# A change to a kernel

A Trainium2 kernel in Tile for eight cores. Each change is traced through the code before it is run; then its result is given, and at the end why.

## The reference

~~~python
import numpy as np
import jax
import jax.numpy as jnp
def _softmax(x, axis=-1):
    return jax.nn.softmax(x, axis=axis)
def _gelu(x):
    return jax.nn.gelu(x, approximate=True)
def _silu(x):
    return jax.nn.silu(x)
def _sigmoid(x):
    return jax.nn.sigmoid(x)
def _layernorm(x, axis=-1, eps=1e-05):
    m = jnp.mean(x, axis=axis, keepdims=True)
    v = jnp.var(x, axis=axis, keepdims=True)
    return (x - m) / jnp.sqrt(v + eps)
def _scatter_add(tgt, idx, src, axis=0):
    return tgt.at[idx].add(src)
def _segment_sum(src, seg, n):
    return jax.ops.segment_sum(src, seg, n)
kernel_name = 'mk_xattn_ffn_d1_seqx_r4_d457e2'
def setup_float32(seed: int=0):
    np.random.seed(seed)
    _w = jnp.asarray
    def _rec_inputs():
        import jax
        import jax.numpy as jnp
        _rk = jax.random.key(0)
        x = 7.22e-05 + 1 * jax.random.normal(jax.random.fold_in(_rk, 1), (4, 512, 512), jnp.float32)
        _lenS = 512 - jax.random.randint(jax.random.fold_in(_rk, 7), (4,), 0, max(1, 512 // 4) + 1, jnp.int32)
        _lenS2 = 512 - jax.random.randint(jax.random.fold_in(_rk, 8), (4,), 0, max(1, 512 // 4) + 1, jnp.int32)
        _ctx_1024P = jax.random.normal(jax.random.fold_in(_rk, 11), (4, 16, 256), jnp.float32)
        _ctx_1024c = jax.random.dirichlet(jax.random.fold_in(_rk, 511), 0.3 * jnp.ones((16,), jnp.float32), (4, 512))
        _ctx_1024t = jnp.einsum('bsk,bkd->bsd', _ctx_1024c, _ctx_1024P)
        _ctx_1024t = _ctx_1024t * jax.lax.rsqrt(jnp.mean(jnp.square(_ctx_1024t)) + 1e-12) * 0.953939
        ctx_1024 = 2.81802e-05 + 1.00001 * (_ctx_1024t + 0.3 * jax.random.normal(jax.random.fold_in(_rk, 611), (4, 512, 256), jnp.float32))
        return (x, ctx_1024)
    x, ctx_1024 = _rec_inputs()
    def _L0_xattn_setup():
        import jax, jax.numpy as jnp
        import numpy as np
        key = jax.random.key(0)
        ks = jax.random.split(key, 6)
        B, L, N, C, D = (8, 128, 512, 256, 128)
        return {'teacher_logits': jax.random.normal(ks[0], (B, L, N), dtype=jnp.float32), 'teacher_features': jax.random.normal(ks[1], (B, N, C), dtype=jnp.float32), 'Wq': jax.random.normal(ks[2], (D, C), dtype=jnp.float32) * (1.0 / np.sqrt(C)), 'bq': jnp.zeros((D,), dtype=jnp.float32), 'Wk': jax.random.normal(ks[3], (D, C), dtype=jnp.float32) * (1.0 / np.sqrt(C)), 'bk': jnp.zeros((D,), dtype=jnp.float32)}
    _L0_xattn_all = _L0_xattn_setup()
    _L0_xattn_in = {k: v for k, v in _L0_xattn_all.items() if k in ('Wq', 'bq', 'Wk', 'bk')}
    del _L0_xattn_all
    def _L0_ffn_setup():
        import jax, jax.numpy as jnp
        import numpy as np
        B, S, H = (2, 256, 512)
        E, K = (8, 2)
        I = 352
        IS = 1408
        WSCALE = 0.02
        key = jax.random.key(0)
        ks = jax.random.split(key, 9)
        f32 = jnp.float32
        return {'hidden_states': jax.random.normal(ks[0], (B, S, H), dtype=f32), 'gate_w': jax.random.normal(ks[1], (E, H), dtype=f32) * WSCALE, 'w_gate': jax.random.normal(ks[2], (E, H, I), dtype=f32) * WSCALE, 'w_up': jax.random.normal(ks[3], (E, H, I), dtype=f32) * WSCALE, 'w_down': jax.random.normal(ks[4], (E, I, H), dtype=f32) * WSCALE, 'sw_gate': jax.random.normal(ks[5], (H, IS), dtype=f32) * WSCALE, 'sw_up': jax.random.normal(ks[6], (H, IS), dtype=f32) * WSCALE, 'sw_down': jax.random.normal(ks[7], (IS, H), dtype=f32) * WSCALE, 'shared_gate_w': jax.random.normal(ks[8], (H, 1), dtype=f32) * WSCALE}
    _L0_ffn_all = _L0_ffn_setup()
    _L0_ffn_in = {k: v for k, v in _L0_ffn_all.items() if k in ('gate_w', 'w_gate', 'w_up', 'w_down', 'sw_gate', 'sw_up', 'sw_down', 'shared_gate_w')}
    del _L0_ffn_all
    return {'x': x, 'ctx_1024': ctx_1024, 'L0_xattn_Wq': _L0_xattn_in['Wq'], 'L0_xattn_bq': _L0_xattn_in['bq'], 'L0_xattn_Wk': _L0_xattn_in['Wk'], 'L0_xattn_bk': _L0_xattn_in['bk'], 'L0_ffn_gate_w': _L0_ffn_in['gate_w'], 'L0_ffn_w_gate': _L0_ffn_in['w_gate'], 'L0_ffn_w_up': _L0_ffn_in['w_up'], 'L0_ffn_w_down': _L0_ffn_in['w_down'], 'L0_ffn_sw_gate': _L0_ffn_in['sw_gate'], 'L0_ffn_sw_up': _L0_ffn_in['sw_up'], 'L0_ffn_sw_down': _L0_ffn_in['sw_down'], 'L0_ffn_shared_gate_w': _L0_ffn_in['shared_gate_w']}
def reference_float32(x, ctx_1024, L0_xattn_Wq, L0_xattn_bq, L0_xattn_Wk, L0_xattn_bk, L0_ffn_gate_w, L0_ffn_w_gate, L0_ffn_w_up, L0_ffn_w_down, L0_ffn_sw_gate, L0_ffn_sw_up, L0_ffn_sw_down, L0_ffn_shared_gate_w):
    import jax
    import jax.numpy as jnp
    def _L0_xattn_ref(teacher_logits, teacher_features, Wq, bq, Wk, bk):
        import jax, jax.numpy as jnp
        import numpy as np
        query = jnp.einsum('bnc,dc->bnd', teacher_features, Wq) + bq
        key = jnp.einsum('bnc,dc->bnd', teacher_features, Wk) + bk
        energy = jnp.einsum('bnd,bmd->bnm', query, key)
        attention = jax.nn.softmax(energy, axis=-1)
        x_m = jnp.einsum('bln,bmn->blm', teacher_logits, attention)
        return x_m
    def _L0_ffn_ref(hidden_states, gate_w, w_gate, w_up, w_down, sw_gate, sw_up, sw_down, shared_gate_w):
        import jax, jax.numpy as jnp
        import numpy as np
        B, S, H = (2, 256, 512)
        E, K = (8, 2)
        I = 352
        IS = 1408
        WSCALE = 0.02
        x = hidden_states
        logits = jnp.einsum('bsh,eh->bse', x, gate_w)
        probs = jax.nn.softmax(logits, axis=-1)
        top_w, top_i = jax.lax.top_k(probs, K)
        top_w = top_w / jnp.sum(top_w, axis=-1, keepdims=True)
        onehot = jax.nn.one_hot(top_i, E, dtype=x.dtype)
        combine = jnp.einsum('bsk,bske->bse', top_w, onehot)
        g = jnp.einsum('bsh,ehi->besi', x, w_gate)
        u = jnp.einsum('bsh,ehi->besi', x, w_up)
        h = jax.nn.silu(g) * u
        expert_out = jnp.einsum('besi,eih->besh', h, w_down)
        moe_out = jnp.einsum('besh,bse->bsh', expert_out, combine)
        sh = jax.nn.silu(x @ sw_gate) * (x @ sw_up)
        shared_out = sh @ sw_down
        shared_gate = jax.nn.sigmoid(x @ shared_gate_w)
        return moe_out + shared_out * shared_gate
    x = x + _L0_xattn_ref(_layernorm(x, axis=-1), ctx_1024, L0_xattn_Wq, L0_xattn_bq, L0_xattn_Wk, L0_xattn_bk)
    x = x + _L0_ffn_ref(_layernorm(x, axis=-1), L0_ffn_gate_w, L0_ffn_w_gate, L0_ffn_w_up, L0_ffn_w_down, L0_ffn_sw_gate, L0_ffn_sw_up, L0_ffn_sw_down, L0_ffn_shared_gate_w)
    return x
_drawn_inputs = setup_float32
def setup_float32(seed=0):
    import zlib
    import numpy as np
    out = dict(_drawn_inputs(seed))
    spreads = {'L0_xattn_bq': (0.0, 0.1), 'L0_xattn_bk': (0.0, 0.8)}
    factors = {'L0_ffn_gate_w': 2.869, 'L0_ffn_shared_gate_w': 7.884}
    for name, (base, spread) in spreads.items():
        noise = np.random.default_rng([zlib.crc32(name.encode()), seed]).standard_normal(out[name].shape)
        drawn = base * np.exp(spread * noise) if base else spread * noise
        out[name] = jnp.asarray(drawn.astype(out[name].dtype))
    for name, factor in factors.items():
        out[name] = (out[name] * factor).astype(out[name].dtype)
    return out
def setup_inputs():
    return {k: jnp.asarray(v).astype(jnp.bfloat16) for k, v in setup_float32(0).items()}
def reference(**inputs):
    out = reference_float32(**{k: v.astype(jnp.float32) for k, v in inputs.items()})
    return jax.tree.map(lambda v: v.astype(jnp.bfloat16), out)
~~~

## The kernel

This version passes the check below.

~~~python
import concourse.bass as bass
import concourse.tile as tile
from concourse import mybir
from concourse.masks import make_identity, make_upper_triangular
from concourse.libnrt import PhysicalAddress
from concourse.replica_groups import get_dma_mask_from_physical, logical_to_physical_core_id
BF = mybir.dt.bfloat16
F32 = mybir.dt.float32
I32 = mybir.dt.int32
ACT = mybir.ActivationFunctionType
ALU = mybir.AluOpType
AX = mybir.AxisListType
ET = mybir.EngineType
CAP = 56
CAP2 = 92
def input_shard_spec():
    ab = ("core_a", "core_b")
    return {
        "x": (ab, "hbm", None),
        "ctx_1024": (ab, None, None),
    }
def kernel(tc, ins, outs):
    nc = tc.nc
    E, I, H, IS, L = 8, 352, 512, 1408, 256
    W, C2 = CAP, CAP2
    x, ctx = ins["x"], ins["ctx_1024"]
    out = outs[0]
    ICH = [(0, 128), (128, 128), (256, 96)]
    with (
        tc.sbuf_pool(name="const", bufs=1) as cp,
        tc.sbuf_pool(name="wts", bufs=1) as wp,
        tc.sbuf_pool(name="work", bufs=1) as kp,
        tc.psum_pool(name="ps", bufs=2) as ps,
        tc.psum_pool(name="psb", bufs=4) as psb,
        tc.psum_pool(name="pso", bufs=1) as pso,
    ):
        ctx_sb = cp.tile([128, 4, 256], BF, name="ctx_sb")
        wqk = cp.tile([128, 2, 256], BF, name="wqk")
        x_sb = cp.tile([128, 2, H], BF, name="x_sb")
        bqk = cp.tile([128, 2], BF, name="bqk")
        gw_sb = cp.tile([9, H], BF, name="gw_sb")
        swg = wp.tile([128, 4, IS], BF, name="swg")
        swu = wp.tile([128, 4, IS], BF, name="swu")
        swd = wp.tile([128, 11, H], BF, name="swd")
        wg = wp.tile([128, E, 4, I], BF, name="wg")
        wu = wp.tile([128, E, 4, I], BF, name="wu")
        wd = wp.tile([128, E, 3, H], BF, name="wd")
        ident = cp.tile([128, 128], BF, name="ident")
        tri = cp.tile([128, 128], BF, name="tri")
        iota = [cp.tile([128, E, 64], BF, name=f"iota{t}") for t in range(2)]
        two = cp.tile([128, 128], BF, name="two")
        ones = cp.tile([128, 1], BF, name="ones")
        bqk_f = cp.tile([128, 2], F32, name="bqk_f")
        nhalf = cp.tile([128, 2], F32, name="nhalf")
        phalf = cp.tile([128, 2], F32, name="phalf")
        scr = cp.tile([128, 1], F32, name="scr")
        wz = cp.tile([128, 128], BF, name="wz")
        ctxT = cp.tile([128, 2, 512], BF, name="ctxT")
        wT = cp.tile([128, 4, 128], BF, name="wT")
        kT = cp.tile([128, 512], BF, name="kT")
        qT = cp.tile([128, 512], BF, name="qT")
        xT = [cp.tile([128, 4, 128], BF, name=f"xT{t}") for t in range(2)]
        dgx = [[cp.tile([128, 128], BF, name=f"dgx{t}{i}") for i in range(2)] for t in range(2)]
        aT = [cp.tile([128, 4, 128], BF, name=f"aT{j}") for j in range(4)]
        x2 = [cp.tile([128, H], F32, name=f"x2_{t}") for t in range(2)]
        x2n = [cp.tile([128, H], BF, name=f"x2n{t}") for t in range(2)]
        x2T = cp.tile([128, 4, L], BF, name="x2T")
        gwT = cp.tile([128, 4, 9], BF, name="gwT")
        selh = [cp.tile([128, 9], BF, name=f"selh{t}") for t in range(2)]
        comb = [cp.tile([128, 9, 1], F32, name=f"comb{t}") for t in range(2)]
        cov = [cp.tile([128, E], BF, name=f"cov{t}") for t in range(2)]
        flag = cp.tile([1, 1 + E], I32, name="flag")
        P = [cp.tile([128, E, 64], BF, name=f"P{t}") for t in range(2)]
        Pw = [cp.tile([128, 4, 2, 64], BF, name=f"Pw{t}") for t in range(2)]
        PT = [cp.tile([128, 4, 128], BF, name=f"PT{t}") for t in range(2)]
        xg = [cp.tile([128, E * C2], BF, name=f"xg{k}") for k in range(4)]
        hT = cp.tile([128, E, 3, 2, 64], BF, name="hT")
        Y = [[cp.tile([128, H], BF, name=f"Y{t}_{q}") for q in range(4)] for t in range(2)]
        hs = [cp.tile([128, L], BF, name=f"hs{c}") for c in range(11)]
        u = [cp.tile([128, H], F32, name=f"u{t}") for t in range(2)]
        pieces = [(0, 0, 256), (0, 256, H), (1, 0, 256), (1, 256, H)]
        recv = [cp.tile([128, 8, c1 - c0], BF, name=f"recv{i}") for i, (t, c0, c1) in enumerate(pieces)]
        y = [r[:, 0, :] for r in recv]
        def tps(srcs, rows=128, pool=None, name="p_b"):
            if pool is None:
                pt = ps.tile([128, len(srcs), 128], BF, name="pt", tag="tp")
            else:
                pt = pool.tile([128, len(srcs), 128], BF, name=name)
            for i, s in enumerate(srcs):
                nc.tensor.transpose(pt[:, i, :rows], s, ident[:rows, :rows])
            return pt[:, :, :rows]
        def warm(n, pool):
            w = ps.tile([128, 128], F32, name="pt", tag="tp") if pool is ps else pool.tile([128, 128], F32, name="acc0")
            for _ in range(n):
                nc.tensor.matmul(w[:], wz[:], wz[:], start=True, stop=True)
        with tc.manual_schedule(engines={ET.PE, ET.DVE, ET.Activation, ET.Pool, ET.SP}):
            nc.sync.dma_start(out=ctx_sb[:], in_=ctx[0].rearrange("(j p) c -> p j c", p=128))
            nc.sync.dma_start(out=wqk[:, 0, :], in_=ins["L0_xattn_Wq"][:, :])
            nc.sync.dma_start(out=wqk[:, 1, :], in_=ins["L0_xattn_Wk"][:, :])
            nc.sync.dma_start(out=x_sb[:], in_=x[0].rearrange("(t p) h -> p t h", p=128))
            nc.sync.dma_start(out=bqk[:, 0:1], in_=ins["L0_xattn_bq"].rearrange("(p o) -> p o", o=1))
            nc.sync.dma_start(out=bqk[:, 1:2], in_=ins["L0_xattn_bk"].rearrange("(p o) -> p o", o=1))
            nc.sync.dma_start(out=gw_sb[0:8, :], in_=ins["L0_ffn_gate_w"][:, :])
            nc.sync.dma_start(out=gw_sb[8:9, :], in_=ins["L0_ffn_shared_gate_w"].rearrange("h o -> o h"))
            sg_v = ins["L0_ffn_sw_gate"].rearrange("(k p) i -> p k i", p=128)
            su_v = ins["L0_ffn_sw_up"].rearrange("(k p) i -> p k i", p=128)
            for c0, c1 in ((0, 640), (640, IS)):
                nc.sync.dma_start(out=swg[:, :, c0:c1], in_=sg_v[:, :, c0:c1])
                nc.sync.dma_start(out=swu[:, :, c0:c1], in_=su_v[:, :, c0:c1])
            for e in range(E):
                nc.sync.dma_start(out=wg[:, e], in_=ins["L0_ffn_w_gate"][e].rearrange("(k p) i -> p k i", p=128))
                nc.sync.dma_start(out=wu[:, e], in_=ins["L0_ffn_w_up"][e].rearrange("(k p) i -> p k i", p=128))
                nc.sync.dma_start(out=wd[:, e, 0:2, :], in_=ins["L0_ffn_w_down"][e, 0:256].rearrange("(k p) h -> p k h", p=128))
                if e % 2 == 0:
                    nc.sync.dma_start(out=wd[0:96, e:e + 2, 2, :], in_=ins["L0_ffn_w_down"][e:e + 2, 256:352].rearrange("e p h -> p e h"))
            nc.sync.dma_start(out=swd[:], in_=ins["L0_ffn_sw_down"].rearrange("(k p) h -> p k h", p=128))
            nc.vector.memset(wz[:], 0.0)
            make_identity(nc, ident[:])
            nc.gpsimd.memset(nhalf[:], -0.5)
            nc.vector.memset(phalf[:], 0.5)
            nc.vector.memset(scr[:], 0.0)
            nc.vector.memset(ones[:], 1.0)
            nc.vector.memset(two[:], 2.0)
            for t in range(2):
                nc.vector.memset(selh[t][:, 8:9], 0.5)
            nc.scalar.activation(scr[:], scr[:], ACT.Exp)
            make_upper_triangular(nc, tri[:], val=2.0, diag=False)
            for t in range(2):
                nc.gpsimd.iota(iota[t][:], pattern=[[0, E], [1 - 2 * t, 64]], base=-256 + t * (W - 1), channel_multiplier=0,
                               allow_small_or_imprecise_dtypes=True)
                nc.gpsimd.memset(P[t][:, :, W:64], 0.0)
            nc.gpsimd.memset(hT[:], 0.0)
            warm(22, pso)
            def ctx_t(h):
                return tps([ctx_sb[:, j, c * 128:(c + 1) * 128] for c in range(2) for j in (2 * h, 2 * h + 1)])
            def ctx_out(h, copy, p):
                copy(ctxT[:, :, h * 256:h * 256 + 256].rearrange("p c (j q) -> p c j q", j=2), p.rearrange("p (c j) q -> p c j q", c=2))
            def w_t(w):
                p = tps([wqk[:, w, c * 128:(c + 1) * 128] for c in range(2)], pool=psb)
                nc.vector.tensor_copy(wT[:, 2 * w:2 * w + 2, :], p)
            ctx_out(0, nc.scalar.copy, ctx_t(0))
            w_t(1)
            ctx_out(1, nc.vector.tensor_copy, ctx_t(1))
            w_t(0)
            sm = kp.tile([128, 2], F32, name="sm")
            sqo = kp.tile([128, 512], BF, name="sqo")
            nc.scalar.activation(sqo[:], x_sb[:, 0, :], ACT.Identity, accum_out=sm[:, 0:1])
            nc.scalar.activation(sqo[:], x_sb[:, 0, :], ACT.Square, accum_out=sm[:, 1:2])
            nc.vector.tensor_copy(bqk_f[:], bqk[:])
            pk = psb.tile([128, 512], F32, name="p_b")
            pq0 = psb.tile([128, 512], F32, name="p_b")
            pq = psb.tile([128, 512], F32, name="p_b")
            for h in range(2):
                hsl = slice(h * 256, h * 256 + 256)
                for c in range(2):
                    nc.tensor.matmul(pk[:, hsl], wT[:, 2 + c, :], ctxT[:, c, hsl], start=(c == 0), stop=(c == 1))
            for p, lo, hi in ((pq0, 0, 128), (pq, 128, 512)):
                for c in range(2):
                    nc.tensor.matmul(p[:, lo:hi], wT[:, c, :], ctxT[:, c, lo:hi], start=(c == 0), stop=(c == 1))
            nc.scalar.activation(kT[:], pk[:], ACT.Identity, bias=bqk_f[:, 1:2])
            mv1 = [kp.tile([128, 2], F32, name=f"mva{t}") for t in range(2)]
            ve1 = kp.tile([128, 2], F32, name="ve1")
            sd1 = kp.tile([128, 2], F32, name="sd1")
            rs1 = kp.tile([128, 2], F32, name="rs1")
            sdh = kp.tile([128, 2], BF, name="sdh")
            sdl = kp.tile([128, 2], F32, name="sdl")
            nm1 = kp.tile([128, 2], F32, name="nm1")
            sta = kp.tile([128, 6], F32, name="sta")
            nc.vector.tensor_scalar_mul(nm1[:, 0:1], sm[:, 0:1], -1.0 / H)
            nc.vector.tensor_scalar_mul(mv1[0][:, 0:1], sm[:, 0:1], 1.0 / H)
            nc.vector.tensor_scalar(mv1[0][:, 1:2], sm[:, 1:2], 1.0 / H, 1e-5, ALU.mult, ALU.add)
            nc.vector.tensor_scalar_add(qT[:, 0:128], pq0[:, 0:128], bqk_f[:, 0:1])
            nc.vector.scalar_tensor_tensor(ve1[:, 0:1], mv1[0][:, 0:1], nm1[:, 0:1], mv1[0][:, 1:2], ALU.mult, ALU.add)
            nc.vector.bn_stats(sta[:], x_sb[:, 1, :])
            def std1(t):
                ts = slice(t, t + 1)
                nc.gpsimd.tensor_tensor(sd1[:, ts], ve1[:, ts], phalf[:, 0:1], ALU.pow)
                nc.gpsimd.tensor_copy(sdh[:, ts], sd1[:, ts])
                nc.gpsimd.tensor_sub(sdl[:, ts], sd1[:, ts], sdh[:, ts])
                nc.gpsimd.tensor_scalar_mul(dgx[t][0][:], ident[:], sd1[:, ts])
                nc.gpsimd.tensor_scalar_mul(dgx[t][1][:], ident[:], sdl[:, ts])
            std1(0)
            pxT = [tps([x_sb[:, t, k * 128:(k + 1) * 128] for k in range(4)], pool=(None, pso)[t], name="acc1") for t in range(2)]
            nc.scalar.activation(qT[:, 128:512], pq[:, 128:512], ACT.Identity, bias=bqk_f[:, 0:1])
            nc.scalar.copy(xT[0][:], pxT[0])
            sc = []
            for j in range(4):
                p = psb.tile([128, 512], F32, name="p_b")
                nc.tensor.matmul(p[:], qT[:, j * 128:(j + 1) * 128], kT[:], start=True, stop=True)
                sc.append(p)
            pg = tps([gw_sb[:, k * 128:(k + 1) * 128] for k in range(4)], rows=9)
            ex = [kp.tile([128, 512], BF, name=f"ex{j}") for j in range(4)]
            zs = [kp.tile([128, 1], F32, name=f"z{j}") for j in range(4)]
            dgs = [kp.tile([128, 128], BF, name=f"dg{j}") for j in range(4)]
            nms = [kp.tile([128, 1], F32, name=f"nmx{j}") for j in range(4)]
            def rowmax(j):
                nc.vector.reduce_max(nms[j][:], sc[j][:], axis=AX.X, negate=True)
                nc.scalar.activation(ex[j][:], sc[j][:], ACT.Exp, bias=nms[j][:], accum_out=zs[j][:])
            rz = [kp.tile([128, 1], F32, name=f"rz{j}") for j in range(4)]
            def recip(j):
                nc.vector.reciprocal(rz[j][:], zs[j][:])
            def diag(j):
                nc.vector.tensor_scalar_mul(dgs[j][:], ident[:], rz[j][:])
            pa = [None] * 4
            def a_t(j):
                if j == 3:
                    pa[3] = [pa3a, pa3b]
                    ph = pa[3]
                else:
                    pa[j] = ps.tile([128, 4, 128], F32, name="pt", tag="tp") if j else pa0
                    ph = [pa[j][:, 0:2, :], pa[j][:, 2:4, :]]
                for k in range(4):
                    nc.tensor.matmul(ph[k // 2][:, k % 2, :], ex[j][:, k * 128:(k + 1) * 128], dgs[j][:], start=True, stop=True)
            pa0 = psb.tile([128, 4, 128], F32, name="p_b")
            pa3a = psb.tile([128, 2, 128], F32, name="p_b")
            at01 = psb.tile([128, 2, 128], F32, name="p_b")
            pa3b = psb.tile([128, 2, 128], F32, name="p_b")
            at = [[None, None], [None, None]]
            def fl(t, h):
                return at[t][h][:].rearrange("p j q -> p (j q)")
            def at_x(t, h, pool):
                at[t][h] = at01 if (t, h) == (0, 1) else pool.tile([128, 2, 128], F32, name=f"acc{t}" if pool is pso else "p_b")
                for i in range(2):
                    nc.tensor.matmul(fl(t, h), dgx[t][i][:], x_sb[:, t, h * 256:h * 256 + 256], start=(i == 0), stop=False)
            def attn(j, t):
                for k in range(4):
                    nc.tensor.matmul(at[t][j // 2][:, j % 2, :], xT[t][:, k, :], aT[j][:, k, :], start=False, stop=(j % 2 == 1 and k == 3))
            sts = [kp.tile([128, 2, 6], F32, name=f"stb{t}") for t in range(2)]
            mvb = kp.tile([128, 2, 2], F32, name="mvb")
            ve5 = kp.tile([128, 2], F32, name="ve5")
            veb = kp.tile([128, 2], F32, name="veb")
            rsb = kp.tile([128, 2], F32, name="rsb")
            nmr = kp.tile([128, 2], F32, name="nmr")
            def x2_stats(t, h):
                nc.vector.bn_stats(sts[t][:, h, :], fl(t, h))
            def x2_copy(t, h):
                nc.scalar.activation(x2[t][:, h * 256:h * 256 + 256], fl(t, h), ACT.Identity,
                                     bias=nm1[:, t:t + 1], scale=rs1[:, t:t + 1])
            def x2_rstd(t):
                nc.vector.bn_aggr(mvb[:, t, :], sts[t][:])
                nc.gpsimd.tensor_tensor(veb[:, t:t + 1], mvb[:, t, 1:2], ve5[:, t:t + 1], ALU.add)
                nc.gpsimd.tensor_tensor(rsb[:, t:t + 1], veb[:, t:t + 1], nhalf[:, 0:1], ALU.pow)
            rowmax(0)
            nc.vector.bn_aggr(mv1[1][:], sta[:])
            rowmax(1)
            nc.vector.tensor_scalar_add(ve1[:, 1:2], mv1[1][:, 1:2], 1e-5)
            rowmax(2)
            std1(1)
            nc.gpsimd.tensor_tensor(rs1[:], ve1[:], nhalf[:], ALU.pow)
            rowmax(3)
            recip(0)
            recip(1)
            at_x(0, 0, pso)
            at_x(0, 1, psb)
            nc.vector.tensor_copy(gwT[:], pg)
            diag(0)
            a_t(0)
            diag(1)
            a_t(1)
            recip(2)
            diag(2)
            a_t(2)
            recip(3)
            nc.scalar.copy(aT[0][:], pa[0][:])
            diag(3)
            a_t(3)
            attn(0, 0)
            nc.vector.tensor_copy(aT[1][:], pa[1][:])
            nc.scalar.copy(aT[2][:], pa[2][:])
            nc.vector.tensor_copy(aT[3][:, 2:4, :], pa[3][1][:])
            nc.scalar.copy(aT[3][:, 0:2, :], pa[3][0][:])
            nc.scalar.activation(scr[:], scr[:], ACT.Silu)
            nc.vector.tensor_copy(xT[1][:], pxT[1])
            for j in range(1, 4):
                attn(j, 0)
            at_x(1, 0, pso)
            at_x(1, 1, psb)
            for j in range(4):
                attn(j, 1)
            x2c = [kp.tile([128, H], BF, name=f"x2c{t}") for t in range(2)]
            dg2 = [kp.tile([128, 128], BF, name=f"dgr{t}") for t in range(2)]
            def x2_scale(t):
                nc.vector.tensor_scalar_mul(dg2[t][:], ident[:], rsb[:, t:t + 1])
            def x2_neg(t):
                nc.vector.tensor_scalar_mul(nmr[:, t:t + 1], mvb[:, t, 0:1], -1.0)
            def x2_cent(t, h):
                nc.scalar.activation(x2c[t][:, h * 256:h * 256 + 256], fl(t, h), ACT.Identity, bias=nmr[:, t:t + 1])
            x2_stats(0, 0)
            nc.vector.tensor_scalar_mul(ve5[:], ve1[:], 1e-5)
            x2_stats(0, 1)
            x2_rstd(0)
            x2_neg(0)
            for t in range(2):
                nc.vector.scalar_tensor_tensor(nm1[:, t:t + 1], mv1[t][:, 0:1], -1.0, rs1[:, t:t + 1], ALU.mult, ALU.mult)
            x2_cent(0, 0)
            x2_cent(0, 1)
            x2_copy(0, 1)
            x2_stats(1, 0)
            x2_scale(0)
            x2_stats(1, 1)
            x2_rstd(1)
            x2_neg(1)
            warm(4, ps)
            def gu_sh(c, p, t0, t1):
                for w, M in enumerate((swg, swu)):
                    for k in range(4):
                        nc.tensor.matmul(p[:, w, t0:t1], M[:, k, c * 128:(c + 1) * 128], x2T[:, k, t0:t1],
                                         start=(k == 0), stop=(k == 3))
            def act_sh(c, p):
                s = kp.tile([128, L], BF, name="s_g", bufs=4)
                nc.scalar.activation(s[:], p[:, 0, :], ACT.Silu)
                nc.vector.tensor_mul(hs[c][:], s[:], p[:, 1, :])
            thp, m8s = [], []
            def router_a(t):
                p = ps.tile([128, 9], F32, name="pt", tag="tp")
                for k in range(4):
                    nc.tensor.matmul(p[:], x2T[:, k, t * 128:(t + 1) * 128], gwT[:, k, :], start=(k == 0), stop=(k == 3))
                m8 = kp.tile([128, 8], F32, name=f"m8{t}")
                nc.vector.max(m8[:], p[:, 0:8])
                nc.vector.tensor_scalar(selh[t][:, 0:8], p[:, 0:8], m8[:, 1:2], 0.5, ALU.is_ge, ALU.mult)
                nb = kp.tile([128, 1], F32, name=f"nb{t}")
                nc.vector.tensor_scalar(nb[:], m8[:, 0:1], m8[:, 1:2], -0.5, ALU.add, ALU.mult)
                th = kp.tile([128, 9], F32, name=f"th{t}")
                nc.scalar.activation(th[:, 0:8], p[:, 0:8], ACT.Tanh, bias=nb[:])
                nc.scalar.activation(th[:, 8:9], p[:, 8:9], ACT.Tanh, scale=0.5)
                thp.append(th)
            def router_b(t):
                pos = ps.tile([128, 2, E], F32, name="pt", tag="tp")
                nc.tensor.matmul(pos[:, 0, :], tri[:], selh[t][:, 0:8], start=True, stop=True)
                sel = selh[t][:, 0:8]
                if t == 1:
                    nc.tensor.matmul(pos[:, 1, :], tri[:], selh[1][:, 0:8], start=True, stop=False)
                    nc.tensor.matmul(pos[:, 1, :], two[:], selh[0][:, 0:8], start=False, stop=True)
                    selk = kp.tile([128, E], BF, name="selk")
                    nc.vector.scalar_tensor_tensor(selk[:], pos[:, 1, :], C2 - 0.5, sel, ALU.is_lt, ALU.mult)
                    sel = selk[:]
                pm = kp.tile([128, E, 1], BF, name=f"pm{t}")
                nc.vector.scalar_tensor_tensor(pm[:, :, 0], sel, -512.0, pos[:, 0, :], ALU.mult, ALU.add)
                nc.vector.tensor_tensor(P[t][:, :, 0:W], iota[t][:, :, 0:W], pm[:].broadcast_to([128, E, W]), ALU.is_equal)
                nc.vector.scalar_tensor_tensor(comb[t][:, :, 0], thp[t][:], 1.0, selh[t][:], ALU.add, ALU.mult)
                if t == 1:
                    late = kp.tile([128, E], F32, name="late")
                    nc.vector.tensor_scalar(late[:], pos[:, 1, :], C2 - 0.5, None, ALU.is_ge)
                    nc.vector.scalar_tensor_tensor(late[:], pos[:, 0, :], W - 0.5, late[:], ALU.is_ge, ALU.max)
                    nc.gpsimd.tensor_mul(cov[1][:], late[:], comb[1][:, 0:8, 0])
                else:
                    nc.vector.scalar_tensor_tensor(cov[0][:], pos[:, 0, :], W - 0.5, comb[0][:, 0:8, 0], ALU.is_ge, ALU.mult)
            pc = [psb.tile([128, 2, L], F32, name="p_b") for _ in range(3)]
            def x2_t(t):
                for h in range(2):
                    p = ps.tile([128, 2, 128], F32, name="pt", tag="tp")
                    for k in range(2):
                        nc.tensor.matmul(p[:, k, :], x2c[t][:, (2 * h + k) * 128:(2 * h + k + 1) * 128], dg2[t][:], start=True, stop=True)
                    (nc.scalar.copy if h else nc.vector.tensor_copy)(x2T[:, 2 * h:2 * h + 2, t * 128:(t + 1) * 128], p[:])
            x2_t(0)
            nc.vector.tensor_scalar(x2c[1][:, 0:256], fl(1, 0), mvb[:, 1, 0:1], None, ALU.subtract)
            x2_cent(1, 1)
            x2_copy(1, 1)
            x2_scale(1)
            router_a(0)
            gu_sh(0, pc[0], 0, 128)
            gu_sh(1, pc[1], 0, 128)
            x2_t(1)
            gu_sh(2, pc[2], 0, 128)
            router_a(1)
            for t in range(2):
                nc.gpsimd.tensor_scalar_mul(x2n[t][:], x2c[t][:], rsb[:, t:t + 1])
            gu_sh(0, pc[0], 128, L)
            act_sh(0, pc[0])
            gu_sh(1, pc[1], 128, L)
            act_sh(1, pc[1])
            router_b(0)
            gu_sh(2, pc[2], 128, L)
            act_sh(2, pc[2])
            def shared_gu(c):
                p = psb.tile([128, 2, L], F32, name="p_b")
                gu_sh(c, p, 0, L)
                act_sh(c, p)
            shared_gu(3)
            router_b(1)
            shared_gu(4)
            for t in range(2):
                pw4 = P[t][:].rearrange("p (q r) s -> p q r s", r=2)
                cb4 = comb[t][:, 0:8, :].rearrange("p (q r) o -> p q r o", r=2)
                for r in range(2):
                    nc.gpsimd.tensor_mul(Pw[t][:, :, r ^ t, :], pw4[:, :, r, :], cb4[:, :, r, :].broadcast_to([128, 4, 64]))
            def gather(f, k):
                p = psb.tile([128, 4, C2], F32, name="p_b")
                fs = slice(4 * f, 4 * f + 4)
                for t, lo, hi in ((0, 0, W), (1, C2 - W, W), (1, W, C2)):
                    w0 = t * (C2 - W)
                    nc.tensor.matmul(p[:, :, lo:hi], x2n[t][:, k * 128:(k + 1) * 128], P[t][:, fs, lo - w0:hi - w0],
                                     start=(lo != C2 - W), stop=(t == 1))
                (nc.scalar.copy if k % 2 else nc.vector.tensor_copy)(
                    xg[k][:, f * 4 * C2:(f + 1) * 4 * C2], p[:].rearrange("p e s -> p (e s)"))
            for i, c in enumerate(range(5, 11)):
                for j in ((), (0,), (1,), (2,), (3,), (4,))[i]:
                    gather(j // 4, j % 4)
                shared_gu(c)
            def down(e):
                p = ps.tile([128, H], F32, name="pt", tag="tp")
                for i, (o, m) in enumerate(ICH):
                    nc.tensor.matmul(p[:], hT[:m, e, i, :, :].rearrange("p a s -> p (a s)"), wd[:m, e, i, :],
                                     start=(i == 0), stop=(i == 2))
                a = e % 2
                nc.scalar.copy(Y[a][e // 2][0:64, :], p[0:64, :])
                nc.vector.tensor_copy(Y[1 - a][e // 2][64:128, :], p[64:128, :])
            for e in range(E):
                for i, (o, m) in enumerate(ICH):
                    p = psb.tile([128, 2, C2], F32, name="p_b")
                    for w, M in enumerate((wg, wu)):
                        for k in range(4):
                            nc.tensor.matmul(p[:m, w, :], M[:, e, k, o:o + m], xg[k][:, e * C2:(e + 1) * C2],
                                             start=(k == 0), stop=(k == 3))
                    s = kp.tile([128, C2], BF, name="s_e", bufs=4)
                    nc.scalar.activation(s[:m], p[:m, 0, :], ACT.Silu)
                    for t in range(2):
                        w0 = t * (C2 - W)
                        nc.vector.tensor_mul(hT[:m, e, i, t ^ (e % 2), 0:W], s[:m, w0:w0 + W], p[:m, 1, w0:w0 + W])
                if e > 0:
                    down(e - 1)
                if e < 3:
                    gather(1, e + 1)
                elif e < 5:
                    x2_copy(e - 3, 0)
                elif e < 7:
                    t = e - 5
                    p = tps([Pw[t][:, q].rearrange("p r s -> p (r s)") for q in range(4)], pool=pso, name=f"acc{t}")
                    nc.vector.tensor_copy(PT[t][:], p)
                elif e == 7:
                    pf = pso.tile([1, 2, E], F32, name="acc1")
                    for t in range(2):
                        nc.tensor.matmul(pf[:, t, :], ones[:], cov[t][:], start=True, stop=True)
                    fm = kp.tile([1, 1 + E], F32, name="fm")
                    nc.vector.reduce_max(fm[:, 0:1], pf[:].rearrange("p t e -> p (t e)"), axis=AX.X)
                    nc.vector.reduce_max(fm[:, 1:1 + E], pf[:].rearrange("p t e -> p e t"), axis=AX.X)
                    nc.vector.tensor_scalar(flag[:], fm[:], 0.0, None, ALU.is_gt)
            def shared_down(i, lo, hi):
                t, c0, c1 = pieces[i]
                if lo == 0:
                    sh[i] = pso.tile([128, 256], F32, name=f"acc{i % 2}")
                for c in range(lo, hi):
                    nc.tensor.matmul(sh[i][:], hs[c][:, t * 128:(t + 1) * 128], swd[:, c, c0:c1], start=(c == 0), stop=(c == 10))
            sh = [None] * 4
            shared_down(0, 0, 3)
            down(E - 1)
            shared_down(0, 3, 11)
        fv = nc.values_load(flag[0:1, 0:1], min_val=0, max_val=1)
        with tc.If(fv != 0, preferred_fallthrough_block=False):
            with tc.For_i(0, E, 1) as e:
                fe = nc.values_load(flag[0:1, bass.ds(e + 1, 1)], min_val=0, max_val=1)
                with tc.If(fe != 0):
                    es = bass.ds(e, 1)
                    p = ps.tile([128, L], F32, name="pt", tag="tp")
                    for t in range(2):
                        nc.tensor.matmul(p[:, t * 128:(t + 1) * 128], cov[t][:, es].broadcast_to([128, 128]), ident[:],
                                         start=True, stop=True)
                    cb = kp.tile([128, L], BF, name="cb", bufs=2)
                    nc.scalar.copy(cb[:], p[:])
                    acc = [psb.tile([128, 512], F32, name="p_b") for t in range(2)]
                    for i, (o, m) in enumerate(ICH):
                        p = psb.tile([128, 2, L], F32, name="p_b")
                        for w, M in enumerate((wg, wu)):
                            for k in range(4):
                                nc.tensor.matmul(p[:m, w, :], M[:, es, k, o:o + m].rearrange("p a m -> p (a m)"), x2T[:, k, :],
                                                 start=(k == 0), stop=(k == 3))
                        s = kp.tile([128, L], BF, name="s_g", bufs=4)
                        nc.scalar.activation(s[:m], p[:m, 0, :], ACT.Silu)
                        h0 = kp.tile([128, L], BF, name="h0", bufs=2)
                        nc.vector.tensor_mul(h0[:m], s[:m], p[:m, 1, :])
                        h1 = kp.tile([128, L], BF, name="h1", bufs=2)
                        nc.vector.tensor_mul(h1[:m], h0[:m], cb[:m])
                        for t in range(2):
                            nc.tensor.matmul(acc[t][:], h1[:m, t * 128:(t + 1) * 128], wd[:m, es, i, :].rearrange("p a h -> p (a h)"),
                                             start=(i == 0), stop=(i == 2))
                    for t in range(2):
                        nc.vector.tensor_add(x2[t][:], acc[t][:], x2[t][:])
        SPLIT = [((0, 8, nc.sync),), ((0, 1, nc.scalar), (1, 8, nc.sync)),
                 ((0, 3, nc.sync), (3, 7, nc.sync), (7, 8, nc.scalar)), ((0, 3, nc.sync), (3, 7, nc.sync), (7, 8, nc.scalar))]
        sem0 = [sum(len(g) for g in SPLIT[:i]) - (i > 1) for i in range(5)]
        ov = out.rearrange("b (s t p) h -> t p (b s) h", s=2, t=2)
        with tc.collective(replica_groups=[list(range(8))], shared_outs=[r[:] for r in recv], sems=sem0[4] + 1) as tcc:
            for i, (t, c0, c1) in enumerate(pieces):
                cs = slice(c0, c1)
                if i > 0:
                    shared_down(i, 0, 11)
                moe = psb.tile([128, c1 - c0], F32, name="p_b")
                for q in range(4):
                    nc.tensor.matmul(moe[:], PT[t][:, q, :], Y[t][q][:, cs], start=(q == 0), stop=(q == 3))
                nc.vector.scalar_tensor_tensor(u[t][:, cs], sh[i][:], comb[t][:, 8, :], x2[t][:, cs], ALU.mult, ALU.add)
                nc.vector.tensor_add(y[i], moe[:], u[t][:, cs])
                for arm in tc.SwitchCoreId([ET.Pool, ET.SP, ET.Activation], n=128):
                    rank = arm.logical % 8
                    root = logical_to_physical_core_id(arm.logical - rank, arm.node_id_4, trn_type="TRN2")
                    groups = SPLIT[i]
                    if rank == 0:
                        if i == 0:
                            tcc.wait_entry_barrier(synchronizes=[recv[0][:]])
                        for g, (r0, r1, eng) in enumerate(groups):
                            total = 0
                            for r in range(max(r0, 1), r1):
                                src = logical_to_physical_core_id(arm.logical + r, arm.node_id_4, trn_type="TRN2")
                                total += bin(get_dma_mask_from_physical(src, root)).count("1")
                            if total:
                                tcc.wait_inc(tcc.sems[sem0[i] + g - (i == 1)], total, acquire=[recv[i][:, max(r0, 1):r1, :]])
                            eng.dma_start(out=ov[t][:, r0:r1, cs], in_=recv[i][:, r0:r1, :])
                    else:
                        pa = PhysicalAddress.from_phys(root)
                        mask = get_dma_mask_from_physical(arm.pa.phys, root)
                        tcc.remote_dma(recv[i][:, rank, :], y[i], remote_sem=tcc.sems[sem0[i] + [g for g, (r0, r1, eng) in enumerate(groups) if r0 <= rank < r1][0] - (i == 1)], pid=pa.pnc, routing_id=pa.rid,
                                       dma_engine_mask=mask, local_sem=tcc.sems[sem0[4]])
                        if i == 3:
                            tcc.wait_inc(tcc.sems[sem0[4]], 4 * bin(mask).count("1"), acquire_for_writing=y, block_collective=True)
~~~

## The check

Each version is built for the chip and then run in the instruction-level simulator with its race detector on. The run must end, and the outputs must be finite and agree with the reference within bounds. A version can fail by a data race, a semaphore race, a deadlock, NaN or inf, wrong values, a read of memory that it has not written, or a refusal by the build. The simulator fills memory that was never written with NaN and refuses most reads of bytes that still belong to an earlier tile. Tile gives a tile its slot at its first write; tiles of one tag take their slots in the order in which the code first writes them, while other ready work may be reordered; a deadlock over slots is found when the kernel is built.

## Change 1, to the kernel above

~~~diff
--- before.py
+++ after.py
@@ -80,7 +80,7 @@
         u = [cp.tile([128, H], F32, name=f"u{t}") for t in range(2)]
         pieces = [(0, 0, 256), (0, 256, H), (1, 0, 256), (1, 256, H)]
         recv = [cp.tile([128, 8, c1 - c0], BF, name=f"recv{i}") for i, (t, c0, c1) in enumerate(pieces)]
-        y = [r[:, 0, :] for r in recv]
+        subs = [(0, 0, 0, 256), (1, 0, 256, 512), (2, 1, 0, 256), (3, 1, 256, 384), (3, 1, 384, 512)]
         def tps(srcs, rows=128, pool=None, name="p_b"):
             if pool is None:
                 pt = ps.tile([128, len(srcs), 128], BF, name="pt", tag="tp")
@@ -436,12 +436,12 @@
                     nc.vector.reduce_max(fm[:, 1:1 + E], pf[:].rearrange("p t e -> p e t"), axis=AX.X)
                     nc.vector.tensor_scalar(flag[:], fm[:], 0.0, None, ALU.is_gt)
             def shared_down(i, lo, hi):
-                t, c0, c1 = pieces[i]
+                _, t, c0, c1 = subs[i]
                 if lo == 0:
-                    sh[i] = pso.tile([128, 256], F32, name=f"acc{i % 2}")
+                    sh[i] = pso.tile([128, c1 - c0], F32, name=f"acc{i % 2}")
                 for c in range(lo, hi):
                     nc.tensor.matmul(sh[i][:], hs[c][:, t * 128:(t + 1) * 128], swd[:, c, c0:c1], start=(c == 0), stop=(c == 10))
-            sh = [None] * 4
+            sh = [None] * len(subs)
             shared_down(0, 0, 3)
             down(E - 1)
             shared_down(0, 3, 11)
@@ -475,39 +475,43 @@
                                              start=(i == 0), stop=(i == 2))
                     for t in range(2):
                         nc.vector.tensor_add(x2[t][:], acc[t][:], x2[t][:])
-        SPLIT = [((0, 8, nc.sync),), ((0, 1, nc.scalar), (1, 8, nc.sync)),
-                 ((0, 3, nc.sync), (3, 7, nc.sync), (7, 8, nc.scalar)), ((0, 3, nc.sync), (3, 7, nc.sync), (7, 8, nc.scalar))]
-        sem0 = [sum(len(g) for g in SPLIT[:i]) - (i > 1) for i in range(5)]
+        SPLIT = [((0, 7, nc.sync), (7, 8, nc.scalar)), ((0, 7, nc.sync), (7, 8, nc.scalar)), ((0, 3, nc.sync), (3, 7, nc.sync), (7, 8, nc.scalar)), ((0, 3, nc.sync), (3, 7, nc.sync), (7, 8, nc.scalar))]
+        sem0 = [sum(len(g) for g in SPLIT[:i]) for i in range(5)]
+        local = sem0[4]
         ov = out.rearrange("b (s t p) h -> t p (b s) h", s=2, t=2)
-        with tc.collective(replica_groups=[list(range(8))], shared_outs=[r[:] for r in recv], sems=sem0[4] + 1) as tcc:
-            for i, (t, c0, c1) in enumerate(pieces):
-                cs = slice(c0, c1)
-                if i > 0:
-                    shared_down(i, 0, 11)
-                moe = psb.tile([128, c1 - c0], F32, name="p_b")
+        with tc.collective(replica_groups=[list(range(8))], shared_outs=[r[:] for r in recv], sems=local + 1) as tcc:
+            for n, (i, t, a0, a1) in enumerate(subs):
+                c0, c1 = pieces[i][1:]
+                cs, ls = slice(a0, a1), slice(a0 - c0, a1 - c0)
+                if n > 0:
+                    shared_down(n, 0, 11)
+                moe = psb.tile([128, a1 - a0], F32, name="p_b")
                 for q in range(4):
                     nc.tensor.matmul(moe[:], PT[t][:, q, :], Y[t][q][:, cs], start=(q == 0), stop=(q == 3))
-                nc.vector.scalar_tensor_tensor(u[t][:, cs], sh[i][:], comb[t][:, 8, :], x2[t][:, cs], ALU.mult, ALU.add)
-                nc.vector.tensor_add(y[i], moe[:], u[t][:, cs])
+                nc.vector.scalar_tensor_tensor(u[t][:, cs], sh[n][:], comb[t][:, 8, :], x2[t][:, cs], ALU.mult, ALU.add)
+                nc.vector.tensor_add(recv[i][:, 0, ls], moe[:], u[t][:, cs])
                 for arm in tc.SwitchCoreId([ET.Pool, ET.SP, ET.Activation], n=128):
                     rank = arm.logical % 8
                     root = logical_to_physical_core_id(arm.logical - rank, arm.node_id_4, trn_type="TRN2")
-                    groups = SPLIT[i]
                     if rank == 0:
-                        if i == 0:
+                        if n == 0:
                             tcc.wait_entry_barrier(synchronizes=[recv[0][:]])
-                        for g, (r0, r1, eng) in enumerate(groups):
+                        if a1 < c1:
+                            continue
+                        parts = sum(v[0] == i for v in subs)
+                        for g, (r0, r1, eng) in enumerate(SPLIT[i]):
                             total = 0
                             for r in range(max(r0, 1), r1):
                                 src = logical_to_physical_core_id(arm.logical + r, arm.node_id_4, trn_type="TRN2")
-                                total += bin(get_dma_mask_from_physical(src, root)).count("1")
-                            if total:
-                                tcc.wait_inc(tcc.sems[sem0[i] + g - (i == 1)], total, acquire=[recv[i][:, max(r0, 1):r1, :]])
-                            eng.dma_start(out=ov[t][:, r0:r1, cs], in_=recv[i][:, r0:r1, :])
+                                total += parts * bin(get_dma_mask_from_physical(src, root)).count("1")
+                            tcc.wait_inc(tcc.sems[sem0[i] + g], total, acquire=[recv[i][:, max(r0, 1):r1, :]])
+                            eng.dma_start(out=ov[t][:, r0:r1, c0:c1], in_=recv[i][:, r0:r1, :])
                     else:
                         pa = PhysicalAddress.from_phys(root)
                         mask = get_dma_mask_from_physical(arm.pa.phys, root)
-                        tcc.remote_dma(recv[i][:, rank, :], y[i], remote_sem=tcc.sems[sem0[i] + [g for g, (r0, r1, eng) in enumerate(groups) if r0 <= rank < r1][0] - (i == 1)], pid=pa.pnc, routing_id=pa.rid,
-                                       dma_engine_mask=mask, local_sem=tcc.sems[sem0[4]])
-                        if i == 3:
-                            tcc.wait_inc(tcc.sems[sem0[4]], 4 * bin(mask).count("1"), acquire_for_writing=y, block_collective=True)
+                        g = [r0 <= rank < r1 for r0, r1, eng in SPLIT[i]].index(True)
+                        tcc.remote_dma(recv[i][:, rank, ls], recv[i][:, 0, ls], remote_sem=tcc.sems[sem0[i] + g], pid=pa.pnc,
+                                       routing_id=pa.rid, dma_engine_mask=mask, local_sem=tcc.sems[local])
+                        if n == len(subs) - 1:
+                            tcc.wait_inc(tcc.sems[local], len(subs) * bin(mask).count("1"),
+                                         acquire_for_writing=[r[:, 0, :] for r in recv], block_collective=True)
~~~

### Trace

1. The diff, hunk by hunk.
   - `y` is removed. `subs` lists five (piece, t, a0, a1) entries, with piece 3 cut at column 384.
   - `shared_down` takes its columns from `subs`; `sh` has five entries; `pso` tiles are `[128, c1 - c0]` F32 under tags `acc0`/`acc1`.
   - `SPLIT` has 2, 2, 3, 3 groups; `sem0` loses its `- (i > 1)`; `local = sem0[4]`; `sems=local + 1`.
   - The tail loop runs over `subs`; `ls` is the slice inside `recv[i]`; `moe` is narrower; the DVE add writes `recv[i][:, 0, ls]`.
   - Rank 0 skips an unfinished piece by `continue`, scales `total` by `parts`, and has no `if total`.
   - Other ranks send `recv[i][:, 0, ls]`; the final local wait counts `len(subs)`.

2. Slices by hand.
   - n=0: i=0, c0,c1=0,256, `cs`=0:256, `ls`=0:256.
   - n=1: i=1, 256,512, `ls`=0:256.
   - n=2: i=2, t=1, `ls`=0:256.
   - n=3: i=3, c0,c1=256,512, `cs`=256:384, `ls`=0:128.
   - n=4: `cs`=384:512, `ls`=128:256.
   - `recv[3]` is `[128, 8, 256]`, so the two slices tile slot 0 exactly. `ov[t][:, r0:r1, c0:c1]` writes the whole 256-column piece, as `pieces[i][1:]` says. Every output column is therefore produced once.

3. PSUM. Are there more live banks?
   - The tags are unchanged: `tp` 2, `p_b` 4, `acc0` and `acc1` one each, eight banks in all.
   - `name=f"acc{i % 2}"` gives acc0, acc1, acc0, acc1, acc0 for n=0..4.
   - `sh[4]` takes the slot of `sh[2]`, whose only reader is the DVE `scalar_tensor_tensor` of n=2, issued before `shared_down(4, 0, 11)`. `sh[3]` likewise follows the reader of `sh[1]`. Tile orders the slot reuse.
   - Each tile has one accumulation group of 11 matmuls, `start=(c == 0)` to `stop=(c == 10)`, with 128 or 256 columns. `moe` is a separate bank with four matmuls.
   - The DVE operation has one PSUM tensor input (`sh[n]`), with `comb` and `x2` in SBUF. The add has `moe` in PSUM and `u` in SBUF, which is legal under the one-PSUM-input rule.

4. Semaphore indices. `sem0[i] = sum(len(g) for g in SPLIT[:i])` gives 0, 2, 4, 7, 10.
   - Piece 0 uses 0 and 1; piece 1 uses 2 and 3; piece 2 uses 4 to 6; piece 3 uses 7 to 9. Local is 10, and 11 are requested.
   - The earlier numbering skipped one index because group (0, 1) of piece 1 had no remote sender. No such group remains, so dropping `- (i == 1)` on both the sender and the waiter agrees.
   - Sender index: `[r0 <= rank < r1 ...].index(True)`. Rank 1 in piece 0 gives 0, rank 7 gives 1. In piece 3, rank 2 gives group 0, rank 3 gives 1 and rank 7 gives 2. The waiter uses the same `sem0[i] + g`. The index is evaluated only where rank is nonzero.

5. Can a wait be met early? Piece 3 has two DMAs per sender on one semaphore.
   - Let m_r be the popcount of rank r's mask. Group 1 of piece 3 receives m_3+…+m_6 from n=3 and the same from n=4.
   - The wait is `parts * bin(...).count("1")` summed, with `parts = sum(v[0] == i for v in subs)` = 2, hence exactly twice that sum.
   - The warning about two DMAs in flight sharing one semaphore in the Trainium skill's DMA: Bandwidth & Descriptors page concerns intermediate counts. This wait is for the total of every increment ever made, so no mixture of the two meets it before both land. The earlier pieces have `parts` 1.

6. Is any total zero now that `if total` is gone? The groups starting at 0 are (0,7) and (0,3), which use r=1..6 and r=1..2; (3,7) and (7,8) are nonempty. Each includes a remote sender, so each total is positive.

7. The `continue` on rank 0. At n=3, `a1 < c1` is 384 < 512, so no wait or store is issued. At n=4 it is 512 < 512, false, and the stores follow. For n=0..2, a1 equals c1.
   - `wait_entry_barrier` stands before the `continue` and runs at n=0 regardless.
   - `continue` advances the `SwitchCoreId` iteration and leaves an empty arm for rank 0. How the builder lowers a wholly empty arm is not printed; nothing in the shown code makes it illegal.

8. Root reads. At n=4 the store of `recv[3][:, 0:3, :]` reads slot 0 columns 0:128 (DVE at n=3), 128:256 (DVE at n=4), and slots 1:3 after the acquire. Tile tracks the DVE writes; the acquire covers `max(r0, 1):r1`. The (7,8) stores on `nc.scalar` read only slot 7, acquired under their own semaphore. All bytes have writers.

9. Sender source reuse. Does the DVE add at n=4 touch bytes that the n=3 remote DMA is still reading?
   - The DMA reads slot 0 columns 0:128, bytes 0 to 255 of the row. The add writes columns 128:256, bytes 256 to 511. They are disjoint in every partition, so no order is required.
   - A false dependency would need tracking coarser than the access pattern, which nothing printed shows. The remote destination columns are disjoint in the same way.

10. The local semaphore. Five DMAs of m increments give 5m; the wait, at n=4 only, is `len(subs) * bin(mask).count("1")` = 5m. It comes after all five sends, and `acquire_for_writing` lists slot 0 of all four tiles, matching what `y` listed. A value of 4m would have been early; 5m is the maximum reachable.

11. Queue cycles. On the root, SP waits for pieces 0, 1, 2, 3 in that order. Activation now waits for rank 7 of pieces 0 and 1 as well, but the tail gives it no compute that PE or DVE needs. Senders produce pieces in the same order and wait on nothing from the root after the entry barrier. No cycle forms.

12. Weighing. Numerically each column keeps the same sum. The riskiest new access is the doubled increment on semaphores 7 to 9 with two halves in one `recv[3]` slot; `total += parts * ...` and the disjoint `ls` close it. What is left is builder behaviour over an empty arm and 11 collective semaphores. The forecast is that the version passes.

Verdict before the run: it passes the check (chance of passing: 83 in 100).

### Result

The version passed the check.

## Why change 1 passed

A near version gave wrong values:

~~~text
AssertionError: relative error 4.189676e-01 > 2e-2
assert 0.4189676339538143 < 0.02
~~~

From that version to this one (the hunks that bear on the fault; 2 others are left out):

~~~diff
--- before.py
+++ after.py
@@ -131,5 +131,4 @@
                 nc.gpsimd.memset(P[t][:, :, W:64], 0.0)
             nc.gpsimd.memset(hT[:], 0.0)
-            nc.gpsimd.memset(recv[3][:], 0.0)
             warm(22, pso)
             def ctx_t(h):
@@ -477,39 +476,42 @@
                     for t in range(2):
                         nc.vector.tensor_add(x2[t][:], acc[t][:], x2[t][:])
-        SPLIT = [((0, 8, nc.sync),), ((0, 1, nc.scalar), (1, 8, nc.sync)),
-                 ((0, 3, nc.sync), (3, 7, nc.sync), (7, 8, nc.scalar)), ((0, 3, nc.sync), (3, 7, nc.sync), (7, 8, nc.scalar))]
-        sem0 = [sum(len(g) for g in SPLIT[:i]) - (i > 1) for i in range(5)]
+        SPLIT = [((0, 7, nc.sync), (7, 8, nc.scalar)), ((0, 7, nc.sync), (7, 8, nc.scalar)), ((0, 3, nc.sync), (3, 7, nc.sync), (7, 8, nc.scalar)), ((0, 3, nc.sync), (3, 7, nc.sync), (7, 8, nc.scalar))]
+        sem0 = [sum(len(g) for g in SPLIT[:i]) for i in range(5)]
+        local = sem0[4]
         ov = out.rearrange("b (s t p) h -> t p (b s) h", s=2, t=2)
-        with tc.collective(replica_groups=[list(range(8))], shared_outs=[r[:] for r in recv], sems=sem0[4] + 1) as tcc:
-            for i, (t, c0, c1) in enumerate(pieces):
-                cs = slice(c0, c1)
-                if i > 0:
-                    shared_down(i, 0, 11)
-                moe = psb.tile([128, c1 - c0], F32, name="p_b")
+        with tc.collective(replica_groups=[list(range(8))], shared_outs=[r[:] for r in recv], sems=local + 1) as tcc:
+            for n, (i, t, a0, a1) in enumerate(subs):
+                c0, c1 = pieces[i][1:]
+                cs, ls = slice(a0, a1), slice(a0 - c0, a1 - c0)
+                if n > 0:
+                    shared_down(n, 0, 11)
+                moe = psb.tile([128, a1 - a0], F32, name="p_b")
                 for q in range(4):
                     nc.tensor.matmul(moe[:], PT[t][:, q, :], Y[t][q][:, cs], start=(q == 0), stop=(q == 3))
-                nc.vector.scalar_tensor_tensor(u[t][:, cs], sh[i][:], comb[t][:, 8, :], x2[t][:, cs], ALU.mult, ALU.add)
-                nc.vector.tensor_add(y[i], moe[:], u[t][:, cs])
+                nc.vector.scalar_tensor_tensor(u[t][:, cs], sh[n][:], comb[t][:, 8, :], x2[t][:, cs], ALU.mult, ALU.add)
+                nc.vector.tensor_add(recv[i][:, 0, ls], moe[:], u[t][:, cs])
                 for arm in tc.SwitchCoreId([ET.Pool, ET.SP, ET.Activation], n=128):
                     rank = arm.logical % 8
                     root = logical_to_physical_core_id(arm.logical - rank, arm.node_id_4, trn_type="TRN2")
-                    groups = SPLIT[i]
                     if rank == 0:
-                        if i == 0:
+                        if n == 0:
                             tcc.wait_entry_barrier(synchronizes=[recv[0][:]])
-                        for g, (r0, r1, eng) in enumerate(groups):
+                        if a1 < c1:
+                            continue
+                        parts = sum(v[0] == i for v in subs)
+                        for g, (r0, r1, eng) in enumerate(SPLIT[i]):
                             total = 0
                             for r in range(max(r0, 1), r1):
                                 src = logical_to_physical_core_id(arm.logical + r, arm.node_id_4, trn_type="TRN2")
-                                total += bin(get_dma_mask_from_physical(src, root)).count("1")
-                            if total:
-                                tcc.wait_inc(tcc.sems[sem0[i] + g - (i == 1)], total, acquire=[recv[i][:, max(r0, 1):r1, :]])
-                            eng.dma_start(out=ov[t][:, r0:r1, cs], in_=recv[i][:, r0:r1, :])
+                                total += parts * bin(get_dma_mask_from_physical(src, root)).count("1")
+                            tcc.wait_inc(tcc.sems[sem0[i] + g], total, acquire=[recv[i][:, max(r0, 1):r1, :]])
+                            eng.dma_start(out=ov[t][:, r0:r1, c0:c1], in_=recv[i][:, r0:r1, :])
                     else:
                         pa = PhysicalAddress.from_phys(root)
                         mask = get_dma_mask_from_physical(arm.pa.phys, root)
-                        W_ = 16 if i == 3 and (rank != 7) else 256
-                        tcc.remote_dma(recv[i][:, rank, :W_], recv[i][:, 0, :W_], remote_sem=tcc.sems[sem0[i] + [g for g, (r0, r1, eng) in enumerate(groups) if r0 <= rank < r1][0] - (i == 1)], pid=pa.pnc, routing_id=pa.rid,
-                                       dma_engine_mask=mask, local_sem=tcc.sems[sem0[4]])
-                        if i == 3:
-                            tcc.wait_inc(tcc.sems[sem0[4]], 4 * bin(mask).count("1"), acquire_for_writing=y, block_collective=True)
+                        g = [r0 <= rank < r1 for r0, r1, eng in SPLIT[i]].index(True)
+                        tcc.remote_dma(recv[i][:, rank, ls], recv[i][:, 0, ls], remote_sem=tcc.sems[sem0[i] + g], pid=pa.pnc,
+                                       routing_id=pa.rid, dma_engine_mask=mask, local_sem=tcc.sems[local])
+                        if n == len(subs) - 1:
+                            tcc.wait_inc(tcc.sems[local], len(subs) * bin(mask).count("1"),
+                                         acquire_for_writing=[r[:, 0, :] for r in recv], block_collective=True)
~~~

The place most easily broken is piece 3. Its slot 0 is now filled and sent in two halves, and the root stores all 256 columns at once. Two lines of the code keep it right. With `ls = slice(a0 - c0, a1 - c0)`, the subs (3, 1, 256, 384) and (3, 1, 384, 512) give 0:128 and 128:256, and `recv[i][:, rank, ls]` pushes exactly those, so the whole row of every sender arrives. With `parts = sum(v[0] == i for v in subs)`, which is 2 for piece 3, the announced total covers both sends; the root's store reads slots named in `acquire` and so is held until both have landed.

The near version shows what full coverage prevents. Its `W_ = 16 if i == 3 and (rank != 7) else 256` made ranks 1 to 6 send only columns 0:16 of piece 3. Columns 16:256 of those slots kept the zeros of `nc.gpsimd.memset(recv[3][:], 0.0)`, so the values were finite and nothing unwritten was read. The counts were still met, and the store wrote zeros for those cores: relative error 4.189676e-01 against 2e-2. The message names no tensor region, but the differing lines leave no other likely cause. The rule, from the code: the sent slices must tile the stored range.

On a chip. No chip run of this version is shown, and a pass in the simulator leaves that open.

The trace in hindsight. Step 2 decided it, by running `ls` and finding that 0:128 and 128:256 tile slot 0, with step 5 supplying the doubled total. The recount agrees: `sem0` is 0, 2, 4, 7, 10, local is index 10, 11 semaphores in all, and the final wait is 5 times the mask count. Step 7 left the lowering of an empty arm open, and step 9 the grain of dependency tracking; the pass settles that the build accepts the arm and that the detector found no race in the halves. Step 6 rests on nonzero masks from a helper whose body is not printed.

To carry over. When a send between cores is cut into parts, check that the parts' slices tile exactly the range that the receiver stores, and that the announced total counts every part; a met semaphore count alone does not show that all columns were sent.
